# A change to a kernel

A Trainium2 kernel in raw Bass. Each change is traced through the code before it is run; then its result is given, and at the end why.

## The inputs

The reference program's inputs, by name, type and shape:

~~~text
x: float32 [4, 512, 256]
cond_256: float32 [4, 64]
L0_cond_Wqkv: float32 [768, 256]
L0_cond_bqkv: float32 [768]
L0_cond_Wout: float32 [256, 256]
L0_cond_bout: float32 [256]
L0_cond_Wc1: float32 [256, 320]
L0_cond_bc1: float32 [256]
L0_cond_Wc2: float32 [16, 256]
L0_cond_bc2: float32 [16]
L0_cond_We1: float32 [256, 64]
L0_cond_be1: float32 [256]
L0_cond_We2: float32 [256, 256]
L0_cond_be2: float32 [256]
L0_cond_ln_g: float32 [256]
L0_cond_ln_b: float32 [256]
L1_cond_q_right: float32 [4, 64]
L1_cond_spectral_gate: float32 [1, 1, 1, 64]
~~~

## The kernel

This version passes the check below. Parts that the changes do not touch are left out, as marked.

~~~python
from contextlib import ExitStack
import concourse.bass as bass
from concourse import mybir
ALU = mybir.AluOpType
ACT = mybir.ActivationFunctionType
AX_X = mybir.AxisListType.X
F32 = mybir.dt.float32
F32R = mybir.dt.float32r
P = 128
B, S, E = 4, 512, 256
H, HD, CD = 16, 16, 64
KT = E // P
IT = S // P
HG = 4
G = H // HG
GF = HG * HD
VW = 32
# ... lines 18 to 21 left out
TERMS = 3
MAX_ROW = TERMS * HD
HALF = P // 2
PAIRS = H // 2
K_LO, Q_LO = 0, 2
PER = G * IT * 2
GS = IT * 2
STEPS = B * PER
RING = 6
SMAX = 3
def pair_of(s):
    b, r = divmod(s, PER)
    return b, r // GS, s % IT, r % GS // IT
def step_of(b, g, j, pp):
    return PER * b + GS * g + IT * pp + j
def av_step(n):
    return GS * (n // IT) + IT + 1 + n % IT
AHEAD = 6
# ... lines 40 to 45 stand in the diff
TILE_PLACES = {0: (FIRST, LAST), 5: (FIRST, LAST), 6: (MIDDLE,), 7: (FIRST, LAST), 8: (LAST,), 10: (FIRST, LAST),
               11: (LAST,), 12: (MIDDLE, LAST), 13: (MIDDLE, LAST)}
def smax_at(s):
    if s < len(FIRST_TILES):
        u = AHEAD + sum(FIRST_TILES[:s])
        return range(u, u + FIRST_TILES[s])
    return range(s + LEAD, min(s + LEAD + 1, STEPS))
def smax_of(u):
# ... lines 54 to 83 stand in the diff
def job_rank(job):
    return JOB_AT[job], job[0] not in FIRST_JOBS or job[1] > 0, RANK.index(job[0])
JOB_ORDER = sorted(JOB_AT, key=job_rank)
LAST_OUT = STEPS - GS + 1
LAST_OUT_STEPS = {LAST_OUT + i: i for i in range(IT)}
# ... lines 89 to 97 stand in the diff
        k = job_bank(job)
        bank[job], before[job], last[k] = k, last[k], job
    return bank, before, last[1]
JOB_BANK, JOB_BEFORE, LAST_IN_1 = job_banks()
X_HIGH = {7: [(1, 0)], 8: [(1, 1)], **{PER * (b - 2) + 14 + 4 * k: [(b, k)] for b in range(2, B) for k in range(KT)}}
def filled_before(job):
    return sum(JOB_BANK[other] == JOB_BANK[job] for other in JOB_ORDER[:JOB_ORDER.index(job)])
# ... lines 105 to 116 left out
def wait(eng, sem, value):
    if value > 0:
        eng.wait_ge(sem, value)
def build(nc, x, xT, wqkT, wvcT, wdir, wc2T, we2T, woutT, w64, rows, frows, cols, pe_table, identity, ones, out):
    with ExitStack() as ctx:
        def sb(name, shape, dt=F32):
            return ctx.enter_context(nc.sbuf_tensor(name, shape, dt))
        def sem(name):
            return ctx.enter_context(nc.semaphore(name))
# ... lines 126 to 137 left out
        ident = sb("ident", [P, P])
# ... lines 139 to 142 left out
        qk_f = sb("qk_f", [P, 2, S])
        qk_hi = sb("qk_hi", [P, 2, S], F32R)
        qk_lo = sb("qk_lo", [P, 2, S], F32R)
        stack = sb("stack", [P, 2, PAIRS, S], F32R)
        vals = sb("vals", [P, IT, H, VW])
        hT = sb("hT", [P, KT, S])
# ... lines 149 to 156 stand in the diff
        v_sum = sb("v_sum", [P, 2, E])
        o_raw = sb("o_raw", [P, S])
        den = sb("den", [P, IT, HG])
        rden = sb("rden", [P, IT, HG])
        o_tok = sb("o_tok", [P, IT, E])
        y = sb("y", [P, 2, IT, E])
# ... lines 163 to 190 left out
        smax_all = ctx.enter_context(nc.psum_tensor("smax_ps", [P, SMAX, S], F32))
        st_all = ctx.enter_context(nc.psum_tensor("st_ps", [P, 2, S], F32))
        o_ps = ctx.enter_context(nc.psum_tensor("o_ps", [P, S], F32))
        job_ps = [ctx.enter_context(nc.psum_tensor(f"job_ps{i}", [P, S], F32)) for i in range(2)] + [o_ps]
        def st_banks(s):
            return smax_all[:, 1:3] if st_pair(s) else st_all[:, :, :]
        def direct_bank(pp, side):
            return ((st_all[:, 0], st_all[:, 1]), (o_ps[:, :], st_all[:, 0]))[pp][side]
        def last_out_bank(i):
            return smax_all[:, 0] if i < 2 else job_ps[1][:, :]
        scratch = nc.dram_tensor("qk_scratch", (2, 2, TERMS, P, S), F32, kind="Internal").ap()
        fa_rows = nc.dram_tensor("fa_rows", (B, S), F32, kind="Internal").ap()
        ones_copy = nc.dram_tensor("ones_copy", (1, (PAIRS - GP) * S), F32, kind="Internal").ap()
        ld_col, ld_wqk, ld_wvc, ld_w64, ld_row = map(
            sem, ("ld_col", "ld_wqk", "ld_wvc", "ld_w64", "ld_row"))
        ld_frow = sem("ld_frow")
        ld_we2, ld_wc2, ld_ident, ld_pe, ld_wo = map(sem, ("ld_we2", "ld_wc2", "ld_ident", "ld_pe", "ld_wo"))
        ld_ones = sem("ld_ones")
# ... lines 209 to 222 stand in the diff
        v_new_done, v_ready, v_blank = sem("v_new_done"), sem("v_ready"), sem("v_blank")
        v_pairs_done, v_sum_done = sem("v_pairs_done"), sem("v_sum_done")
        h_ready, zs_done, ez_done, coh_done = map(sem, ("h_ready", "zs_done", "ez_done", "coh_done"))
        last_out_filled = sem("last_out_filled")
        norm_step, fvec_done, oT_ready = sem("norm_step"), sem("fvec_done"), sem("oT_ready")
        y_done, out_ready = sem("y_done"), sem("out_ready")
        out_stored = [sem(f"out_stored{n}") for n in range(2)]
        pool_step = sem("pool_step")
        map_spread, amap_done, wf_done = sem("map_spread"), sem("amap_done"), sem("wf_done")
        hE_done, fld_done, fpair_done, frecip_done = map(sem, ("hE_done", "fld_done", "fpair_done", "frecip_done"))
        fdev_done, fsq_done = sem("fdev_done"), sem("fsq_done")
        fpairT_done, fmax_done, fexp_done, fatt_done = map(
            sem, ("fpairT_done", "fmax_done", "fexp_done", "fatt_done"))
        fa_written, fa_loaded = sem("fa_written"), sem("fa_loaded")
        QK = ("q0", "k0", "q1", "k1")
        def read_out(job, b):
# ... lines 239 to 249 stand in the diff
                "amap": (amap_done, n + 1), "field_pair": (fpairT_done, 1), "field_logits": (fexp_done, 1),
            }[job.rstrip("01234567")]
        def job_due(job, b, s):
            return JOB_AT.get((job, b)) == s
        def filled(eng, job, b):
# ... lines 255 to 262 stand in the diff
            sp.dma_start(w_dir[:, 0], wdir[0]).then_inc(ld_wdir[0], 16)
            sp.dma_start(col[:, :], cols).then_inc(ld_col, 16)
            sp.dma_start(w_dir[:, 1], wdir[1]).then_inc(ld_wdir[1], 16)
            sp.dma_start(ident[:, :], identity).then_inc(ld_ident, 16)
            sp.dma_start(ones_copy, ones).then_inc(ld_ones, 16)
            sp.dma_start(w_raw[:, :, 2 * E:4 * E],
# ... lines 269 to 273 left out
            for a in range(2):
                at = a * HALF + MAX_ROW
                sp.dma_start(stack[at:at + 1, 1, GP:PAIRS].bitcast(F32),
                             ones_copy.rearrange("o (n s) -> o n s", s=S)).then_inc(ones_filled, 16)
            def load_x(b):
                wait(sp, x_lo_done, b)
# ... lines 280 to 283 left out
            def load_tokens(b):
                wait(sp, y_done, b)
                sp.dma_start(x_tok[:, :, :], x.rearrange("b (i p) e -> b p i e", p=P)[b]).then_inc(ld_tok, 16)
            def write_hi(b, n, side):
                if b:
                    for g in (2 * n, 2 * n + 1):
                        wait(sp, stack_loaded[g], 32 * (b if g else b - 1))
                sp.wait_ge(qk_hi_done, 4 * b + 2 * n + side + 1)
                dst = scratch[n, side].rearrange("t p s -> p t s")
                dst = dst[:, 1:3] if side else dst[:, 0:2]
                sp.dma_start(dst, rows_of(b, n)[1][:, side].bitcast(F32).unsqueeze(1).to_broadcast([P, 2, S])
                             ).then_inc(qk_written, 16)
            def write_lo(b, n, side):
                sp.wait_ge(qk_lo_done, 4 * b + 2 * n + side + 1)
                sp.dma_start(scratch[n, side, K_LO if side else Q_LO],
                             rows_of(b, n)[2][:, side].bitcast(F32)).then_inc(qk_written, 16)
            def read_stack(b, g):
                wait(sp, st_filled, 2 * (PER * (b - 1) + GS * (g + 1)) if b else 0)
                sp.wait_ge(qk_written, 64 * (2 * b + g // 2 + 1))
                for a in range(2):
                    first = g % 2 * HG + 2 * a
                    src = scratch[g // 2].rearrange("a t (r h) s -> (t r) a h s", h=P // HD)
                    sp.dma_start(stack[a * HALF:a * HALF + MAX_ROW, :, 2 * g:2 * g + 2, :].bitcast(F32),
# ... lines 307 to 312 stand in the diff
                wait(sp, oT_ready, KT * b)
                sp.dma_start(fa_now[:, :], fa_rows[b:b + 1].to_broadcast([P, S])).then_inc(fa_loaded, 16)
            def store(b, half):
                sp.wait_ge(out_ready, IT * b + 2 * half + 2)
# ... lines 317 to 330 stand in the diff
            sp.dma_start(frow[:, :], frows.to_broadcast([B, FROW_END])).then_inc(ld_frow, 16)
            load_maxima(2)
            read_stack(0, 3)
            sp.dma_start(wo[:, :, :], woutT.rearrange("(k p) n -> p k n", p=P)).then_inc(ld_wo, 16)
            sp.dma_start(pe_tab[:, :], pe_table).then_inc(ld_pe, 16)
            load_maxima(3)
            load_tokens(0)
            load_maxima(4)
            load_x(2)
            write_hi(1, 0, 0)
            write_lo(1, 0, 0)
            write_hi(1, 0, 1)
            write_lo(1, 0, 1)
            load_maxima(5)
            read_stack(1, 0)
            read_stack(1, 1)
            load_maxima(6)
            write_hi(1, 1, 0)
            write_lo(1, 1, 0)
            write_hi(1, 1, 1)
            write_lo(1, 1, 1)
            load_maxima(7)
            read_stack(1, 2)
            load_maxima(8)
# ... lines 355 to 358 left out
            for b in range(1, B):
                more = b < B - 1
                load_maxima(BP * b + 1)
# ... lines 362 to 364 left out
                load_maxima(BP * b + 2)
                if more:
                    write_hi(b + 1, 0, 0)
                    write_lo(b + 1, 0, 0)
                    write_hi(b + 1, 0, 1)
                    write_lo(b + 1, 0, 1)
                load_maxima(BP * b + 3)
# ... lines 372 to 375 left out
                load_maxima(BP * b + 4)
                if b >= 2:
                    store(b - 2, 1)
                if more:
                    write_hi(b + 1, 1, 0)
                    write_lo(b + 1, 1, 0)
                    write_hi(b + 1, 1, 1)
                    write_lo(b + 1, 1, 1)
                load_maxima(BP * b + 5)
                if more:
                    read_stack(b + 1, 1)
                load_maxima(BP * b + 6)
                load_maxima(BP * b + 7)
# ... lines 389 to 393 left out
                else:
                    load_maxima(BP * b + 8)
# ... lines 396 to 400 left out
        def _(pool):
            count = [0]
            def chain(ins):
                ins.then_inc(pool_step, 1)
# ... lines 405 to 427 left out
            def sum_values(b):
                pool.wait_ge(v_new_done, 2 * (b + 1))
                wait(pool, fvec_done, b)
# ... lines 431 to 433 left out
            def values(b, g):
                pool.wait_ge(v_new_done, 2 * (b + 1))
                wait(pool, av_done, IT * (G * (b - 1) + g + 1) if b else 0)
# ... lines 437 to 440 left out
            def y_parts(dst, tmp, src, n):
                d4 = dst.rearrange("p i (c d) -> p i c d", c=4)
# ... lines 443 to 452 left out
            def y_product(b, k):
                if k == 0:
                    wait(pool, out_stored[b % 2], 32 * (b // 2))
                dst, a, s = y_parts(y[:, b % 2], tmp, x_tok[:, :, :], IT)[k]
                chain(nc.gpsimd.tensor_tensor(dst, a, s, ALU.mult))
            def y_sum(b, k):
                ins = nc.gpsimd.tensor_tensor(y[:, b % 2], y[:, b % 2], tmp, ALU.add)
                if k == 3:
                    ins.then_inc(y_done, 1)
                    pool.wait_ge(y_done, b + 1)
                else:
                    chain(ins)
# ... lines 465 to 489 left out
            for k in range(4):
                dst = q_prod if k else q_map
                chain(nc.gpsimd.tensor_tensor(dst[:, :, :], quat[:, 0, k].unsqueeze(2).to_broadcast([CD, 4, 4]),
# ... lines 493 to 497 left out
            pool.wait_ge(ld_ident, 16)
            nc.gpsimd.tensor_tensor(prod[0:CD].rearrange("d c k e -> d (c k) e"),
                                    ident[0:CD, 0:CD].unsqueeze(1).to_broadcast([CD, 16, CD]),
# ... lines 501 to 570 left out
        def _(act):
            def x_high(b):
                for k in range(KT):
                    act.wait_ge(ld_x_first[k], 16)
                nc.scalar.activation(x_hi[:, b % 2], x_raw[:, :, :], ACT.Copy).then_inc(x_hi_done, 2)
            def x_high_half(b, k):
                act.wait_ge(ld_x, 16 * b)
                wait(act, h_ready, KT * (b - 1))
                wait(act, v_new_done, 2 * (b - 1))
                nc.scalar.activation(x_hi[:, b % 2, k], x_raw[:, k], ACT.Copy).then_inc(x_hi_done, 1)
            def w_high(loaded, value, c0, c1):
                act.wait_ge(loaded, value)
                nc.scalar.activation(w_hi[:, :, c0:c1], w_raw[:, :, c0:c1], ACT.Copy).then_inc(w_hi_done, 1)
            def direct_high(pp, side):
                act.wait_ge(dir_filled, 2 * pp + side + 1)
                n = 2 * pp + side
                nc.scalar.activation(stack[:, side, pp, :], direct_bank(pp, side), ACT.Identity,
                                     scale=col[:, COL_LOW + side:COL_LOW + side + 1],
                                     bias=col[:, COL_DIR_LOW + n:COL_DIR_LOW + n + 1]).then_inc(dir_hi_done, 1)
            def qk_first(n, side):
                ps = filled(act, QK[2 * n + side], 0)
                m = COL_BQK + 2 * side + n
                nc.scalar.activation(rows_of(0, n)[1][:, side, :], ps[:, :], ACT.Identity,
                                     bias=col[:, m:m + 1]).then_inc(qk_hi_done, 1)
                qk_plain(0, n, side)
            def qk_plain(b, n, side):
                ps = filled(act, QK[2 * n + side], b)[:, :]
                if b:
                    act.wait_ge(qk_lo_done, 4 * b + 2 * n + side - 1)
# ... lines 600 to 617 stand in the diff
                    act.wait_ge(hE_done, 4)
                nc.scalar.activation(hT[:, blk, :], ps[:, :], ACT.Tanh,
                                     bias=percond[:, b, blk:blk + 1]).then_inc(h_ready, 1)
            def coherence_rows(b, ps):
                nc.scalar.activation(zs[:, :], ps, ACT.Identity,
                                     bias=col[:, COL_BC2:COL_BC2 + 1]).then_inc(zs_done, 1)
            def field_sums(b, ps):
                wait(act, oT_ready, KT * b)
                nc.scalar.activation(fvec[:, :], ps[:, 0:KT], ACT.Copy).then_inc(fvec_done, 1)
            def coherence_exp(b, ps):
                wait(act, coh_done, b)
                z4 = ps.rearrange("p (i w) -> p i w", w=VW)
                nc.scalar.activation(ez[:, :, :], z4[:, :, 0:H], ACT.Exp, scale=-1.0).then_inc(ez_done, 1)
            def attention_out(b, g):
                act.wait_ge(av_done, IT * (G * b + g + 1))
                wait(act, norm_step, 3 * (G * b + g))
                nc.scalar.activation(o_raw[:, :], o_ps[:, :], ACT.Copy).then_inc(o_raw_done, 1)
            def map_rows(n):
                ps = filled(act, f"amap{n}", 0)
                nc.scalar.activation(amap[:, 2 * n:2 * n + 2].rearrange("p c k d -> p (c k d)"), ps[:, :],
                                     ACT.Copy).then_inc(amap_done, 1)
            def field_rows():
                ps = filled(act, "field_pre", 0)
                nc.scalar.activation(fld[:, 0, :], ps[0:B, 0:E], ACT.Copy, accum_out=fstat[:, 0:1]).then_inc(fld_done, 1)
# ... lines 642 to 644 left out
            def field_turned():
                ps = filled(act, "field_pair", 0)
                nc.scalar.activation(fpairT[:, :], ps[:, 0:B], ACT.Copy).then_inc(fpairT_done, 1)
            def field_exp():
                ps = filled(act, "field_logits", 0)
# ... lines 650 to 652 left out
            def exponentials(s):
                act.wait_ge(st_filled, 2 * (s + 1))
                if s >= RING:
                    b, g, j, _ = pair_of(s - RING)
                    act.wait_ge(av_done, IT * (G * b + g) + j + 1)
                nc.scalar.activation(probs[:, s % RING].rearrange("p a s -> p (a s)"),
                                     st_banks(s).rearrange("p a s -> p (a s)"), ACT.Exp,
# ... lines 660 to 670 stand in the diff
                        if job_due(f"amap{n}", b, s):
                            map_rows(n)
                    if job_due("field_pre", b, s):
                        field_rows()
                    if job_due("field_pair", b, s):
                        field_turned()
                    if job_due("field_logits", b, s):
                        field_exp()
                    for n in range(2):
                        for side in range(2):
                            if job_due(QK[2 * n + side], b, s):
# ... lines 682 to 685 left out
                    for blk in range(KT):
                        if job_due(f"coh{blk}", b, s):
# ... lines 688 to 692 left out
            act.wait_ge(warm_set, 1)
            nc.scalar.activation(zs[0:1, 0:1], warm[0:1, 0:1], ACT.Exp)
            x_high(0)
            act.wait_ge(ld_col, 16)
            direct_high(0, 0)
            direct_high(0, 1)
            w_high(ld_wqk, 16, 0, 2 * E)
            direct_high(1, 0)
            w_high(ld_wvc, 16, 2 * E, 4 * E)
# ... lines 702 to 710 stand in the diff
                exponentials(s)
                if s:
                    read_jobs(s - 1)
                for b, k in X_HIGH.get(s, ()):
                    x_high_half(b, k)
                for n in range(G * B):
# ... lines 717 to 725 stand in the diff
        @block.vector
        def _(dve):
            def direct_low(pp, side):
                ps = direct_bank(pp, side)
                n = 2 * pp + side
                dve.wait_ge(dir_hi_done, n + 1)
                nc.vector.scalar_tensor_tensor(out=stack[:, side, pp, :], in0=ps,
                                               scalar=col[:, COL_DIR + n:COL_DIR + n + 1],
                                               in1=stack[:, side, pp, :].bitcast(F32),
                                               op0=ALU.add, op1=ALU.subtract).then_inc(dir_lo_done, 1)
            def values(b, half):
                ps = filled(dve, f"v{half}", b)
                if half == 0:
                    wait(dve, v_ready, G * b)
                    wait(dve, v_sum_done, b)
                if b == 0:
                    dve.wait_ge(ld_row, 16)
                nc.vector.tensor_tensor(
                    v_new[:, 2 * half:2 * half + 2, :], ps[:, :].rearrange("p (i e) -> p i e", i=2),
                    row[:, ROW_BV:ROW_BV + E].unsqueeze(1).to_broadcast([P, 2, E]), ALU.add).then_inc(v_new_done, 1)
            def coherence(b):
                dve.wait_ge(ez_done, b + 1)
                nc.vector.tensor_scalar(coh[:, :, :], ez[:, :, :], COH_EPS / (1.0 - FI), (1.0 + COH_EPS) / (1.0 - FI),
                                        ALU.mult, ALU.add).then_inc(coh_done, 1)
            def normalise(b, g):
                ps = filled(dve, f"tokens{g}", b)
# ... lines 752 to 763 left out
            def attention_back(b, blk):
                ps = filled(dve, f"back{blk}", b)
                dve.wait_ge(fvec_done, b + 1)
# ... lines 767 to 769 left out
            def output(b, i):
                ps = filled(dve, f"out{i}", b)
# ... lines 772 to 774 left out
            def last_output(half):
                dve.wait_ge(last_out_filled, half + 1)
                dve.wait_ge(y_done, B)
                dst = y[:, (B - 1) % 2, 2 * half:2 * half + 2, :]
                nc.vector.tensor_tensor(dst, last_out_bank(2 * half).rearrange("p (i e) -> p i e", i=2), dst,
                                        ALU.add).then_inc(out_ready, 2)
            def reduce_scores(u):
                b, g, pp, i = smax_of(u)
                for a in range(2):
# ... lines 784 to 791 stand in the diff
                    nc.vector.tensor_scalar(percond[:, :, blk], ps[:, blk * B:(blk + 1) * B],
                                            col[:, COL_BC1 + blk:COL_BC1 + blk + 1], None, ALU.add).then_inc(hE_done, 1)
                    nc.vector.tensor_scalar(hE[:, blk, :], ps[:, (KT + blk) * B:(KT + blk + 1) * B],
                                            col[:, COL_BE1 + blk:COL_BE1 + blk + 1], 0.0,
                                            ALU.add, ALU.max).then_inc(hE_done, 1)
            def read_jobs(s):
                for b in range(B):
                    for g in range(G):
                        if job_due(f"tokens{g}", b, s):
# ... lines 801 to 803 left out
                    for blk in range(KT):
                        if job_due(f"back{blk}", b, s):
                            attention_back(b, blk)
                    if job_due("field_logits", b, s):
                        ps = filled(dve, "field_logits", 0)
                        nc.vector.tensor_reduce(fstat[:, 5:6], ps[0:B, :], AX_X, ALU.max,
                                                negate=True).then_inc(fmax_done, 1)
                    for i in range(IT):
                        if job_due(f"out{i}", b, s):
                            output(b, i)
                    for half in range(2):
# ... lines 815 to 820 stand in the diff
            dve.wait_ge(ld_col, 16)
            direct_low(0, 0)
            direct_low(0, 1)
            for u in range(IT):
                reduce_scores(u)
            direct_low(1, 0)
# ... lines 827 to 830 left out
            for s in range(STEPS):
                read_jobs(s - 1)
                if s == JOB_AT["field_logits", 0] + 2:
# ... lines 834 to 842 left out
        def _(pe):
            def claim(job, b):
                if JOB_BEFORE[job, b] is None:
                    wait(pe, dir_lo_done, 3 if JOB_BANK[job, b] == 2 else 0)
                else:
                    pe.wait_ge(*read_out(*JOB_BEFORE[job, b]))
                return job_ps[JOB_BANK[job, b]], job_filled[JOB_BANK[job, b]]
            def split_product(out_ap, stat, mov, part):
                for n in part:
                    k, a, c = ((0, 0, 0), (1, 0, 0), (0, 0, 1), (1, 0, 1), (0, 1, 0), (1, 1, 0))[n]
                    ins = nc.tensor.matmul(out_ap, stat(a, k), mov(c, k), start=(n == 0), stop=(n == 3 * KT - 1))
                return ins
            w = (w_hi, w_lo)
            xs = (x_hi, x_lo)
            def project(job, b, part=range(3 * KT)):
                if part[0] == 0:
                    claim(job, b)
                k = JOB_BANK[job, b]
                ps, done = job_ps[k], job_filled[k]
                kind, n = job[:-1], int(job[-1])
# ... lines 863 to 868 left out
                if kind == "v":
                    for tile in range(2):
                        i = 2 * n + tile
                        ins = split_product(ps[:, tile * E:(tile + 1) * E],
                                            lambda a, k: xs[a][:, b % 2, k, i * P:(i + 1) * P],
                                            lambda c, k: w[c][:, k, 2 * E:3 * E], part)
                else:
                    c0 = {"q": 0, "k": E, "coh": 3 * E}[kind] + n * P
                    ins = split_product(ps[:, :], lambda a, k: w[a][:, k, c0:c0 + P],
                                        lambda c, k: xs[c][:, b % 2, k, :], part)
                if part[-1] == 3 * KT - 1:
                    ins.then_inc(done, 1)
            def direct(pp, side, k):
                if k == 0:
                    pe.wait_ge(ld_wdir[pp], 16)
                    wait(pe, dir_lo_done, 1 if pp and side else 0)
                if pp == side == 0:
                    pe.wait_ge(ld_x_first[k], 16)
                ins = nc.tensor.matmul(direct_bank(pp, side), w_dir[:, pp, side, k], x_raw[:, k, :], start=(k == 0),
                                       stop=(k == KT - 1))
                if k == KT - 1:
                    ins.then_inc(dir_filled, 1)
            def coherence_rows(b, ps):
                pe.wait_ge(h_ready, KT * (b + 1))
                if b == 0:
                    pe.wait_ge(ld_wc2, 16)
                for k in range(KT):
                    for i in range(IT):
                        ins = nc.tensor.matmul(ps[i * VW:(i + 1) * VW, :], wc2[:, k, :], hT[:, k, i * P:(i + 1) * P],
                                               start=(k == 0), stop=(k == KT - 1))
                return ins
            def coherence_turned(b, ps):
                pe.wait_ge(zs_done, b + 1)
                return nc.tensor.transpose(ps, zs[:, :], ident[:, :])
            def field_out(b, ps):
                pe.wait_ge(v_sum_done, b + 1)
                for blk in range(KT):
# ... lines 906 to 925 stand in the diff
                for i in range(IT):
                    ins = nc.tensor.transpose(ps[:, i * P:(i + 1) * P], o_raw[:, i * P:(i + 1) * P], ident[:, :])
                ins.then_inc(done, 1)
            def by_features(b, blk):
                ps, done = claim(f"back{blk}", b)
                pe.wait_ge(norm_step, 3 * (G * b + 2 * blk + 2))
                for i in range(IT):
                    ins = nc.tensor.transpose(ps[:, i * P:(i + 1) * P], o_tok[:, i, blk * P:(blk + 1) * P], ident[:, :])
                ins.then_inc(done, 1)
            def output(b, i):
                ps, done = claim(f"out{i}", b)
# ... lines 937 to 939 left out
                for k in range(KT):
                    ins = nc.tensor.matmul(ps[:, 0:E], oT[:, b % 2, k, i * P:(i + 1) * P], wf[:, k, :],
                                           start=(k == 0), stop=(k == KT - 1))
                ins.then_inc(done, 1)
            def last_output(i, k):
                if k == 0 and i == 0:
                    pe.wait_ge(oT_ready, KT * (B - 1) + 1)
                    pe.wait_ge(smax_reduced, 2 * STEPS)
# ... lines 948 to 951 left out
                at = i % 2 * E
                ins = nc.tensor.matmul(last_out_bank(i)[:, at:at + E], oT[:, (B - 1) % 2, k, i * P:(i + 1) * P], wf[:, k, :],
                                       start=(k == 0 and i % 2 == 0), stop=(k == 1 and i % 2 == 1))
                if k == 1 and i % 2 == 1:
                    ins.then_inc(last_out_filled, 1)
            def conditions():
                ps, done = claim("cond", 0)
                pe.wait_ge(ld_w64, 16)
                for n, c0 in enumerate((W64_C1, W64_C1 + P, W64_E1, W64_E1 + P)):
                    ins = nc.tensor.matmul(ps[:, n * B:(n + 1) * B], c64[:, c0:c0 + P], c64[:, W64_COND:W64_COND + B],
                                           start=True, stop=True)
                ins.then_inc(done, 1)
            def map_rows(n):
                ps, done = claim(f"amap{n}", 0)
                pe.wait_ge(map_spread, 1)
                nc.tensor.matmul(ps[:, :], n_ones[:, :], prod[0:CD, 2 * n:2 * n + 2].rearrange("d c k e -> d (c k e)"),
                                 start=True, stop=True).then_inc(done, 1)
            def field_rows():
                ps, done = claim("field_pre", 0)
# ... lines 971 to 975 left out
                ins = nc.tensor.matmul(ps[0:B, 0:E], n_ones[0:1, 0:B], frow[0:1, FROW_BE2:FROW_BE2 + E], start=False,
                                       stop=True)
                ins.then_inc(done, 1)
            def field_turned():
                ps, done = claim("field_pair", 0)
                pe.wait_ge(fpair_done, 1)
                nc.tensor.transpose(ps[:, 0:B], fpair[:, :], ident[0:B, 0:B]).then_inc(done, 1)
            def field_logits():
                ps, done = claim("field_logits", 0)
                pe.wait_ge(fpairT_done, 1)
                pe.wait_ge(ld_pe, 16)
                nc.tensor.matmul(ps[0:B, :], fpairT[:, :], pe_tab[:, :], start=True, stop=True).then_inc(done, 1)
            def scores_for_max(u):
                b, g, pp, i = smax_of(u)
                if b == 0 and g == 0:
                    pe.wait_ge(dir_lo_done, 2 * (pp + 1))
                elif u % GS == 0:
                    pe.wait_ge(stack_loaded[g], 32 * (b + 1 if g else b))
                wait(pe, smax_reduced, 2 * u + 2 - SMAX)
                for a in range(2):
                    at = a * HALF
                    nc.tensor.matmul(smax_all[:, (2 * u + a) % SMAX], stack[at:at + MAX_ROW, 0, 2 * g + pp, i * P:(i + 1) * P],
                                     stack[at:at + MAX_ROW, 1, 2 * g + pp, :],
                                     start=True, stop=True).then_inc(smax_filled, 1)
# ... lines 1000 to 1006 stand in the diff
                if s == WIDE + 1:
                    pe.wait_ge(smax_reduced, 2 * STEPS)
                banks = st_banks(s)
                if s == 0:
                    pe.wait_ge(dir_lo_done, 4)
                for a in range(2):
                    at = a * HALF
                    nc.tensor.matmul(banks[:, a], stack[at:at + MAX_ROW + 1, 1, 2 * g + pp, j * P:(j + 1) * P],
                                     stack[at:at + MAX_ROW + 1, 0, 2 * g + pp, :],
                                     start=True, stop=True).then_inc(st_filled, 1)
            def weigh_values(n):
                b, g, j = n // (G * IT), n // IT % G, n % IT
                pe.wait_ge(exp_done, step_of(b, g, j, 1) + 1)
                if j == 0:
                    if n == 0:
                        pe.wait_ge(v_blank, 2)
                        pe.wait_ge(*read_out("v1", 0))
                    pe.wait_ge(v_ready, G * b + g + 1)
                    wait(pe, norm_step, 3 * (G * b + g))
                for h in range(HG):
                    a, pp = divmod(h, 2)
                    ins = nc.tensor.matmul(o_ps[h * VW:(h + 1) * VW, :], vals[:, j, HG * g + h, :],
                                           probs[:, step_of(b, g, j, pp) % RING, a, :], start=(j == 0),
                                           stop=(j == IT - 1))
                ins.then_inc(av_done, 1)
            def first_jobs(s):
                for job in ("v0", "v1", "coh0", "coh1"):
# ... lines 1034 to 1043 stand in the diff
                            by_tokens(b, g)
# ... lines 1045 to 1053 stand in the diff
                if job_due("field_pre", 0, s):
                    field_rows()
                for n in range(2):
                    if job_due(f"amap{n}", 0, s):
                        map_rows(n)
                if job_due("field_pair", 0, s):
                    field_turned()
                if job_due("field_logits", 0, s):
                    field_logits()
                for b in range(B):
                    for i in range(IT):
                        if job_due(f"out{i}", b, s):
                            output(b, i)
                for b in range(1, B):
                    for job in QK + ("v0", "v1", "coh0", "coh1"):
                        if job_due(job, b, s):
                            project(job, b)
            def tiles_at(s, place):
                places = TILE_PLACES.get(s, (FIRST,))
# ... lines 1073 to 1075 left out
            def stay_warm(times):
                pe.wait_ge(exp_done, STEPS)
                for _ in range(times):
                    nc.tensor.matmul(st_all[:, 0, 0:P], warm[:, 0:P], warm[:, 0:P], start=True, stop=True)
            pe.wait_ge(warm_set, 1)
# ... lines 1081 to 1089 left out
            project("q0", 0, range(2 * KT))
            scores_for_max(1)
            project("k0", 0, range(2 * KT))
            scores_for_max(2)
            project("q0", 0, range(2 * KT, 3 * KT))
            project("k0", 0, range(2 * KT, 3 * KT))
# ... lines 1096 to 1102 stand in the diff
            scores_for_max(5)
            conditions()
            for s in range(STEPS):
                scores(s)
                tiles_at(s, FIRST)
                for n in range(B * G * IT):
                    if av_step(n) == s:
# ... lines 1110 to 1123 left out
def kernel(x, cond_256, L0_cond_Wqkv, L0_cond_bqkv, L0_cond_Wout, L0_cond_bout, L0_cond_Wc1, L0_cond_bc1,
# ... lines 1125 to 1146 left out
    def direct(a):
        a = a[:2 * E].reshape(2, H, HD, -1)
        placed = zeros(2, 2, 2, HALF, a.shape[-1])
# ... lines 1150 to 1154 left out
    direct_bias = direct(bqkv).reshape(2, 2, 2, HALF)
    direct_bias[:, 1, :, MAX_ROW] = 1.0
    is_low = zeros(2, 2, HALF)
# ... lines 1158 to 1173 left out
    arrays = {name: np.ascontiguousarray(a) for name, a in arrays.items()}
    nc = bacc.Bacc("TRN2", target_bir_lowering=False, num_devices=1)
    aps = [nc.dram_tensor(name, a.shape, F32, kind="ExternalInput").ap() for name, a in arrays.items()]
# ... lines 1177 to 1179 left out
~~~

## The check

Each version is built for the chip and then run in the instruction-level simulator with its race detector on. The run must end, and the outputs must be finite and agree with the reference within bounds. A version can fail by a data race, a semaphore race, a deadlock, NaN or inf, wrong values, a read of memory that it has not written, or a refusal by the build. The simulator fills memory that was never written with NaN and refuses most reads of bytes that still belong to an earlier tile.

## Change 1, to the kernel above

~~~diff
--- before.py
+++ after.py
@@ -40,6 +40,8 @@
 FIRST_TILES = (2, 0, 0, 1, 1, 2, 1, 2, 1, 1, 2, 1, 2, 2, 0)
 LEAD = AHEAD + sum(FIRST_TILES) - len(FIRST_TILES)
 GP = 2
+TURN = 32
+MAX_PARTS = 16 * (P // TURN)
 BP = G * GP
 WARM = 4
 FIRST, MIDDLE, LAST = range(3)
@@ -54,30 +56,28 @@
     b, r = divmod(u, PER)
     return b, r // GS, r % GS // IT, r % IT
 JOB_STEP = {"q0": 1 - PER, "k0": 4 - PER, "q1": 9 - PER, "k1": 12 - PER, "v0": 17 - PER, "v1": 20 - PER,
-            "coh0": 25 - PER, "coh1": 28 - PER, **{f"max{r}": IT * r - 5 for r in range(BP)},
+            "coh0": 25 - PER, "coh1": 28 - PER, "z": 3, "zT": 7, "field": 19,
             "tokens0": 11, "tokens1": 19, "tokens2": 27, "tokens3": PER + 3, "back0": 27, "back1": PER + 11,
             "out0": PER + 18, "out1": PER + 26, "out2": PER + 34, "out3": PER + 42}
-JOB_STEP_OF = {0: {"q0": -4, "k0": -3, "q1": -2, "k1": -1, "cond": -1, "v0": 0, "max1": 1, "v1": 1, "coh0": 2,
-                   "coh1": 3, "max2": 6, "z": 5, "amap0": 6, "max3": 9, "amap1": 10, "max4": 12, "field_pre": 13,
+JOB_STEP_OF = {0: {"q0": -4, "k0": -3, "q1": -2, "k1": -1, "cond": -1, "v0": 0, "v1": 1, "coh0": 2,
+                   "coh1": 3, "z": 5, "amap0": 6, "zT": 9, "amap1": 10, "field_pre": 13,
                    "field_pair": 21, "field_logits": 24, "back0": 35},
                1: {"q0": 10 - PER, "k0": 12 - PER, "q1": 17 - PER, "k1": 18 - PER, "v0": 20 - PER, "coh0": 25 - PER,
                    "v1": 26 - PER, "coh1": 28 - PER},
                B - 2: {"back1": PER + 9, "out0": PER + 12, "out1": PER + 17, "out2": PER + 18, "out3": PER + 20},
                B - 1: {"back0": 22}}
 FIRST_JOBS = ("v0", "v1", "coh0", "coh1")
-RANK = ["cond", *(f"max{r}" for r in range(BP)), "tokens0", "tokens1", "tokens2", "tokens3", "back0", "back1", "z",
+RANK = ["cond", "z", "zT", "field", "tokens0", "tokens1", "tokens2", "tokens3", "back0", "back1",
         "field_pre", "amap0", "amap1", "field_pair", "field_logits", "out0", "out1", "out2", "out3",
         "q0", "k0", "q1", "k1", "v0", "v1", "coh0", "coh1"]
 BANK_OF = {("cond", 0): 2, ("k0", 0): 1, ("k1", 0): 1, ("v1", 0): 2, ("coh1", 0): 1,
-           ("z", 0): 1, ("field_pre", 0): 1, ("max2", 0): 1, ("max3", 0): 0, ("max4", 0): 1, ("amap1", 0): 1, ("field_pair", 0): 1, ("field_logits", 0): 1,
+           ("z", 0): 1, ("field_pre", 0): 1, ("zT", 0): 0, ("amap1", 0): 1, ("field_pair", 0): 1, ("field_logits", 0): 1,
            ("k1", 1): 1, ("v1", 1): 1, ("back1", B - 1): 0}
-def with_maxima(b):
-    return {"zT": 3, "field": 6} if b == 0 else {"z": 2, "zT": 3, "field": 6}
 def job_steps():
     when = {}
     for b in range(B):
         for name, t in {**JOB_STEP, **JOB_STEP_OF.get(b, {})}.items():
-            if not (b == 0 and name == "max0") and not (b == B - 1 and name.startswith("out")):
+            if not (b == B - 1 and name.startswith("out")):
                 when[name, b] = PER * b + t
     return when
 JOB_AT = job_steps()
@@ -89,9 +89,7 @@
 WIDE = STEPS - LEAD + 2
 def job_bank(job):
     name = job[0].rstrip("01234567")
-    if name == "max":
-        return BANK_OF.get(job, int(job[0][-1]) % 2)
-    return BANK_OF.get(job, {"tokens": 2, "back": 1, "out": 1}.get(name, 0))
+    return BANK_OF.get(job, {"tokens": 2, "back": 1, "out": 1, "zT": 1}.get(name, 0))
 def job_banks():
     bank, before, last = {}, {}, {0: None, 1: None, 2: None}
     for job in JOB_ORDER:
@@ -149,8 +147,8 @@
         zs = sb("zs", [P, P])
         ez = sb("ez", [P, IT, H])
         coh = sb("coh", [P, IT, H])
-        maxima = sb("maxima", [P, 4, 2 * IT])
-        max_rows = sb("max_rows", [2 * IT, P], F32R)
+        maxima = sb("maxima", [P, 4, TURN])
+        max_rows = sb("max_rows", [P, 2, TURN])
         warm = sb("warm", [P, E])
         probs = sb("probs", [P, RING, 2, S])
         v_new = sb("v_new", [P, IT, E])
@@ -209,14 +207,13 @@
         ld_wdir = [sem(f"ld_wdir{pp}") for pp in range(2)]
         ld_x, ld_tok = sem("ld_x"), sem("ld_tok")
         ld_x_first = [sem(f"ld_x_first{k}") for k in range(KT)]
-        maxA_filled = sem("maxA_filled")
         w_hi_done, w_lo_done, x_hi_done, x_lo_done = map(sem, ("w_hi_done", "w_lo_done", "x_hi_done", "x_lo_done"))
         dir_filled, dir_hi_done, dir_lo_done = map(sem, ("dir_filled", "dir_hi_done", "dir_lo_done"))
         job_filled = [sem(f"job_filled{i}") for i in range(3)]
         qk_f_done, qk_hi_done, qk_lo_done, qk_written = map(
             sem, ("qk_f_done", "qk_hi_done", "qk_lo_done", "qk_written"))
         stack_loaded = [sem(f"stack_loaded{g}") for g in range(G)]
-        ones_filled, warm_set = sem("ones_filled"), sem("warm_set")
+        ones_filled, warm_set, maxima_set = sem("ones_filled"), sem("warm_set"), sem("maxima_set")
         smax_filled, smax_reduced = sem("smax_filled"), sem("smax_reduced")
         max_rows_done, max_loaded = sem("max_rows_done"), sem("max_loaded")
         st_filled, exp_done, av_done, o_raw_done = map(sem, ("st_filled", "exp_done", "av_done", "o_raw_done"))
@@ -239,11 +236,8 @@
             n = int(job[-1]) if job[-1].isdigit() else 0
             if job in QK:
                 return qk_f_done, 4 * b + QK.index(job) + 1
-            for beside, r in with_maxima(b).items():
-                if job == f"max{r}":
-                    return {"z": zs_done, "zT": ez_done, "field": fvec_done}[beside], b + 1
             return {
-                "v": (v_new_done, 2 * b + n + 1), "max": (max_rows_done, BP * b + n + 1),
+                "v": (v_new_done, 2 * b + n + 1), "zT": (ez_done, b + 1), "field": (fvec_done, b + 1),
                 "coh": (h_ready, KT * b + n + 1), "z": (zs_done, b + 1),
                 "tokens": (norm_step, 3 * (G * b + n) + 3), "back": (oT_ready, KT * b + n + 1),
                 "out": (out_ready, IT * b + n + 1), "cond": (hE_done, 4), "field_pre": (fld_done, 1),
@@ -255,8 +249,9 @@
             eng.wait_ge(job_filled[JOB_BANK[job, b]], filled_before((job, b)) + 1)
             return job_ps[JOB_BANK[job, b]]
         def maxima_to_stack(eng, p):
-            eng.dma_start(stack[MAX_ROW::HALF, 0, p % BP, :].bitcast(F32).rearrange("a (i p) -> a i p", p=P),
-                          max_rows[:, :].bitcast(F32)).then_inc(max_loaded, 16)
+            for k in range(P // TURN):
+                dst = stack[MAX_ROW::HALF, 0, p % BP, :].bitcast(F32).rearrange("a (i k q) -> a i k q", i=IT, q=TURN)
+                eng.dma_start(dst[:, :, k, :], max_rows[k * TURN:k * TURN + 2 * IT, p % 2, :]).then_inc(max_loaded, 16)
         block = ctx.enter_context(nc.Block())
         @block.sync
         def _(sp):
@@ -307,6 +302,7 @@
                                  src[:, :, first:first + 2, :]).then_inc(stack_loaded[g], 16)
             def load_maxima(p):
                 sp.wait_ge(max_rows_done, p + 1)
+                wait(sp, max_loaded, MAX_PARTS * p)
                 wait(sp, st_filled, 2 * IT * (p - BP + 1))
                 maxima_to_stack(sp, p)
             def load_field(b):
@@ -317,14 +313,17 @@
                 dst = out.rearrange("b (i p) e -> b p i e", p=P)[b]
                 sp.dma_start(dst[:, 2 * half:2 * half + 2, :],
                              y[:, b % 2, 2 * half:2 * half + 2, :]).then_inc(out_stored[b % 2], 16)
-            for side in range(2):
-                write_hi(0, 0, side)
-                write_lo(0, 0, side)
+            write_hi(0, 0, 0)
+            write_lo(0, 0, 0)
+            write_hi(0, 0, 1)
+            load_maxima(0)
+            write_lo(0, 0, 1)
             read_stack(0, 1)
             for side in range(2):
                 write_hi(0, 1, side)
                 write_lo(0, 1, side)
-            sp.wait_ge(max_loaded, 16 * 2)
+            load_maxima(1)
+            sp.wait_ge(max_loaded, MAX_PARTS * 2)
             read_stack(0, 2)
             load_x(1)
             sp.dma_start(we2[:, :, :], we2T.rearrange("(k p) n -> p k n", p=P)).then_inc(ld_we2, 16)
@@ -600,18 +599,6 @@
                 m = COL_BQK + 2 * side + n
                 nc.scalar.activation(rows_of(b, n)[0][:, side, :], ps, ACT.Identity,
                                      bias=col[:, m:m + 1]).then_inc(qk_f_done, 1)
-            def max_row(b, r):
-                p = BP * b + r
-                if p == 0:
-                    act.wait_ge(maxA_filled, 1)
-                    ps = st_all[:, 1]
-                else:
-                    ps = filled(act, f"max{r}", b)
-                wait(act, max_loaded, 16 * p)
-                nc.scalar.activation(max_rows[:, :], ps[0:2 * IT, 0:P], ACT.Copy, scale=-1.0).then_inc(max_rows_done, 1)
-                for beside, at in with_maxima(b).items():
-                    if r == at:
-                        {"z": coherence_rows, "zT": coherence_exp, "field": field_sums}[beside](b, ps[:, P:2 * P])
             def coherence_hidden(b, blk):
                 ps = filled(act, f"coh{blk}", b)
                 if b == 0:
@@ -660,11 +647,12 @@
                                      scale=SCALE).then_inc(exp_done, 1)
             def read_small(s):
                 for b in range(B):
-                    for r in range(BP):
-                        if job_due(f"max{r}", b, s):
-                            max_row(b, r)
                     if job_due("z", b, s):
                         coherence_rows(b, filled(act, "z", b)[:, 0:P])
+                    if job_due("zT", b, s):
+                        coherence_exp(b, filled(act, "zT", b)[:, 0:P])
+                    if job_due("field", b, s):
+                        field_sums(b, filled(act, "field", b))
             def read_jobs(s):
                 for b in range(B):
                     for n in range(2):
@@ -702,9 +690,6 @@
             qk_first(0, 0)
             qk_first(0, 1)
             direct_high(1, 1)
-            max_row(0, 0)
-            act.wait_ge(max_rows_done, 1)
-            maxima_to_stack(act, 0)
             qk_first(1, 0)
             qk_first(1, 1)
             for s in range(STEPS):
@@ -717,9 +702,6 @@
                     if av_step(IT * n + 3) == s:
                         attention_out(n // G, n % G)
                 read_small(s)
-                if s == JOB_AT["max1", 0]:
-                    act.wait_ge(max_rows_done, 2)
-                    maxima_to_stack(act, 1)
                 if s == JOB_AT["field_pre", 0] + 3:
                     field_squares()
             attention_out(B - 1, G - 1)
@@ -784,8 +766,13 @@
                     v = 2 * u + a
                     at = a * IT + i
                     dve.wait_ge(smax_filled, 2 * u + 2)
-                    nc.vector.tensor_reduce(maxima[:, u // IT % 4, at:at + 1], smax_all[:, v % SMAX], AX_X,
-                                            ALU.max).then_inc(smax_reduced, 1)
+                    nc.vector.tensor_reduce(maxima[:, u // IT % 4, at:at + 1].bitcast(F32R), smax_all[:, v % SMAX], AX_X,
+                                            ALU.max, negate=True).then_inc(smax_reduced, 1)
+                if i == IT - 1:
+                    p = u // IT
+                    dve.wait_ge(smax_reduced, 2 * IT * (p + 1))
+                    wait(dve, max_loaded, MAX_PARTS * (p - 1))
+                    nc.vector.transpose(max_rows[:, p % 2, :], maxima[:, p % 4, :]).then_inc(max_rows_done, 1)
             def condition():
                 ps = filled(dve, "cond", 0)
                 for blk in range(KT):
@@ -815,6 +802,8 @@
                         if job_due(f"v{half}", b, s):
                             values(b, half)
             nc.vector.memset(warm[:, :], 1.0).then_inc(warm_set, 1)
+            nc.vector.memset(maxima[:, :, :], 0.0).then_inc(maxima_set, 1)
+            dve.wait_ge(maxima_set, 1)
             dve.wait_ge(x_hi_done, 2)
             nc.vector.tensor_tensor(x_lo[:, 0], x_raw[:, :, :], x_hi[:, 0].bitcast(F32),
                                     ALU.subtract).then_inc(x_lo_done, 1)
@@ -906,20 +895,9 @@
                     ins = nc.tensor.matmul(ps[:, blk:blk + 1], v_sum[:, 0, blk * P:(blk + 1) * P],
                                            vals[:, 0, 0, HD:HD + 1], start=True, stop=True)
                 return ins
-            def maxima_rows(b, r):
-                p = BP * b + r
-                if p == 0:
-                    pe.wait_ge(dir_lo_done, 2)
-                    pe.wait_ge(ld_ident, 16)
-                    ps, done = st_all[:, 1], maxA_filled
-                else:
-                    ps, done = claim(f"max{r}", b)
-                pe.wait_ge(smax_reduced, 2 * IT * (p + 1))
-                ins = nc.tensor.transpose(ps[0:2 * IT, 0:P], maxima[:, p % 4, :], ident[:, :])
-                for beside, at in with_maxima(b).items():
-                    if r == at:
-                        ins = {"z": coherence_rows, "zT": coherence_turned, "field": field_out}[beside](b, ps[:, P:2 * P])
-                ins.then_inc(done, 1)
+            def narrow(job, products, b):
+                ps, done = claim(job, b)
+                products(b, ps[:, 0:P]).then_inc(done, 1)
             def by_tokens(b, g):
                 ps, done = claim(f"tokens{g}", b)
                 pe.wait_ge(o_raw_done, G * b + g + 1)
@@ -1000,7 +978,7 @@
             def scores(s):
                 b, g, j, pp = pair_of(s)
                 if j == 0:
-                    pe.wait_ge(max_loaded, 16 * (s // IT + 1))
+                    pe.wait_ge(max_loaded, MAX_PARTS * (s // IT + 1))
                 if s == GS:
                     pe.wait_ge(ones_filled, 32)
                 wait(pe, exp_done, st_before(s) + 1)
@@ -1034,10 +1012,10 @@
                     if job_due(job, 0, s):
                         project(job, 0)
             def small_jobs(s):
-                for b in range(B):
-                    for r in range(BP):
-                        if job_due(f"max{r}", b, s):
-                            maxima_rows(b, r)
+                for job, products in ("z", coherence_rows), ("zT", coherence_turned), ("field", field_out):
+                    for b in range(B):
+                        if job_due(job, b, s):
+                            narrow(job, products, b)
                 for b in range(B):
                     for g in range(G):
                         if job_due(f"tokens{g}", b, s):
@@ -1045,9 +1023,6 @@
                     for blk in range(KT):
                         if job_due(f"back{blk}", b, s):
                             by_features(b, blk)
-                if job_due("z", 0, s):
-                    ps, done = claim("z", 0)
-                    coherence_rows(0, ps[:, 0:P]).then_inc(done, 1)
             def jobs(s):
                 first_jobs(s)
                 small_jobs(s)
@@ -1096,7 +1071,6 @@
             scores_for_max(3)
             direct(1, 1, 0)
             direct(1, 1, 1)
-            maxima_rows(0, 0)
             project("q1", 0)
             scores_for_max(4)
             project("k1", 0)
~~~

### Trace

1. The hunks, in order.
- Constants: adds `TURN = 32` and `MAX_PARTS = 16 * (128 // 32) = 64`.
- Job tables: the `max*` jobs go. `z`, `zT` and `field` become ordinary jobs. `RANK`, `BANK_OF` and `job_bank` follow.
- SBUF: `maxima` goes from [128,4,8] to [128,4,32] and `max_rows` becomes F32 [128,2,32].
- Semaphores: `maxA_filled` goes, `maxima_set` comes.
- `read_out`: `zT` and `field` map to `ez_done` and `fvec_done`.
- `maxima_to_stack`: four DMAs, 64 counts per pair row.
- SP: `load_maxima` gains a wait on `max_loaded`, and loads 0 and 1 move here from ACT.
- ACT: `max_row` and its two DMA issues go; `read_small` reads the three small jobs.
- DVE: the reduce negates and writes F32R, a transpose per four tiles is added, and a memset.
- PE: `maxima_rows` goes, `narrow` comes, and the `scores` wait scales to 64.

2. Data layout. Is the 32x32 transpose the layout the DMA expects? The Trainium skill's VectorE page says the DVE transpose works on independent 32x32 blocks. Input [128,32] is four blocks down the partitions, so `max_rows[32k+c, p%2, q] = maxima[32k+q, p%4, c]`. Column c is `a * IT + i`, 0 to 7. The DMA for k reads partitions 32k..32k+7 and writes `dst[:, :, k, :]`, shape [2,4,32], at token i*128+32k+q. Source row a*4+i matches. For k=3 the rows are 96..103. The destination partitions are 48 and 112. The layout closes.

3. Sign, rounding, initial bytes. The removed ACT copy had `scale=-1.0`; the reduce now has `negate=True`, the form `fmax` already uses. `max_rows` was F32R by ACT; now the reduce output is `.bitcast(F32R)` and the transpose and DMA move words. Columns 8..31 are zero from `memset(maxima[:, :, :], 0.0)`, followed by `dve.wait_ge(maxima_set, 1)`. No unwritten byte is read. Whether the builder objects to a max reduce into F32R is not shown; a max does not accumulate, but some risk stays. The reduce reads PSUM and the transpose is SBUF to SBUF, both legal placements for VectorE.

4. Same-engine dependency. VectorE needs a semaphore between the reduce and the transpose, since the skill warns that DRAIN is no visibility fence. `dve.wait_ge(smax_reduced, 2 * IT * (p + 1))`: for p=0, u=3 gives 8 increments and the wait is 8; for p=31, 256 and 256. Closed.

5. Reuse of `max_rows`, two slots. The transpose for p waits for `64 * (p - 1)`, meaning loads 0..p-2. Can other DMAs meet that count? `wait(sp, max_loaded, MAX_PARTS * p)` precedes load p, so load p-1 issues only once 64(p-1) is full. Every threshold is a whole sum: p=2 waits 64, p=5 waits 256, p=31 waits 1920. PE waits 64(p+1), also exact. No mixed count. `maxima` slot p%4: the wait at the end of p-1 covers loads through p-3, hence transpose p-4.

6. Can the DVE wait deadlock? `sum(FIRST_TILES)` is 18, so LEAD = 6+18-15 = 9. Tile u=4p+3 comes in PE step 4p-6 in steady state. `scores(4p-8)` already waited for load p-2, so the DVE wait is satisfied by then. Early trips: p=2 is u=11 at step 5, load 0 needed by scores(0). p=3 is u=15 at step 8, load 1 needed by scores(4). p=4 at step 11, load 2 by scores(8). p=5 at step 13, load 3 by scores(12). Closed. Tile u=7 (p=1) is issued at step 0, before scores(4).

7. Is SP's order safe for loads 0 and 1? Load 0 sits behind `write_hi(0,0,0)`, `write_lo(0,0,0)` and `write_hi(0,0,1)`, needing `qk_hi_done` 2 and `qk_lo_done` 1. ACT produces the high parts in `qk_first(0,0)` and `qk_first(0,1)`, before the step loop. Load 1 follows all four low parts, and `qk_first(1,1)` is also before the loop. The writers of `qk_lo_done` are left out; their inputs are prologue products, so no printed line makes them need scores(0) or scores(4). A residual risk stays there. Later loads keep their queue places, and the old ACT wait on `16 * p` at step 4p-5 demanded load p-1, stricter than the new one.

8. The stack row under loads 0 and 1. `direct_high` and `direct_low` write all partitions of `stack[:, side, pp, :]`, row 48 included. Load 0 waits for `max_rows_done` 1, after DVE's `direct_low(0, 0)`. Load 1 waits for tile 7; PE's pp=1 tiles waited `dir_lo_done` 4. Both DMAs land after those writes. Later, `st_filled >= 8(p-7)` guards the old row's readers.

9. Banks and job order. For b>=1, z was beside max2 (step 3, bank 0), zT beside max3 (7, bank 1), field beside max6 (19, bank 0). The new entries give the same: `z` 3 bank 0, `"zT": 1` at 7, `field` 19 bank 0. For b=0: z step 5 bank 1, zT step 9 bank 0, field step 19 bank 0, also as before. PE issues z, zT, field, tokens, back, then `field_pre`, `amap`, matching `RANK`, so `filled_before` counts agree. Bank 0 around zT(0): amap0 at 6, zT at 9, q0 of batch 1 at 10, which claims on `ez_done` 1 from `read_small(9)`. No cycle.

10. Waits that left with `maxima_rows`.
- `dir_lo_done` 2: `scores_for_max` and `scores(0)` (value 4) have their own.
- `ld_ident` 16: this was PE's wait before using `ident`. The first PE use is now `coherence_turned(0)` at step 9, which waits only for `zs_done`. `by_tokens` shows none either. Is it a race with the DMA of `ident`? Pool does `pool.wait_ge(ld_ident, 16)` and then builds `prod` from `ident`; PE's `map_rows(0)` at step 6 does `pe.wait_ge(map_spread, 1)` before multiplying `prod`. The increment of `map_spread` is left out, but it must follow the writing of `prod`. That orders the load before step 9.
- `smax_reduced` 256 at step 119: the wide banks have `s == WIDE + 1` (122) with the same wait, and `last_output` has its own. `st_pair` is left out; the guard's place marks its first wide use.
- `st_all[:, 1]` loses its extra reader; scores(0) still waits `dir_lo_done` 4.

11. Small readers. `narrow` passes `ps[:, 0:P]`; `coherence_rows` writes [32,128] blocks, the transpose [128,128], `field_out` columns 0..1. `field_sums` reads `ps[:, 0:KT]`. `zs` is overwritten only after PE's next z fill, which follows the earlier transpose in PE order. `oT_ready` at KT*b is due by PER*b+11, before field at PER*b+19.

12. Weighing. No certain fault was found. The riskiest new access is PE's read of `ident` at step 9, closed by `pe.wait_ge(map_spread, 1)` at step 6 through Pool's `ld_ident` wait. Next come load 0's place behind the left-out low writers and the F32R reduce output. The forecast is a pass.

Verdict before the run: it passes the check (chance of passing: 84 in 100).

### Result

The version passed the check.

## Why change 1 passed

A near version failed with a semaphore race:

~~~text
SemaphoreRace: SP (I-119) increments semaphore 142:max_loaded from 256 to 272 and is not ordered after PE (I-2467)'s wait for it >= 256, which can be met by SP (I-113) (incremented it to 208), SP (I-114) (incremented it to 224), SP (I-115) (incremented it to 240), SP (I-116) (incremented it to 256) and also by SP (I-114) (incremented it to 224), SP (I-115) (incremented it to 240), SP (I-116) (incremented it to 256) and this update: on hardware the wait may pass after either.
~~~

From that version to this one:

~~~diff
--- before.py
+++ after.py
@@ -303,4 +303,5 @@
             def load_maxima(p):
                 sp.wait_ge(max_rows_done, p + 1)
+                wait(sp, max_loaded, MAX_PARTS * p)
                 wait(sp, st_filled, 2 * IT * (p - BP + 1))
                 maxima_to_stack(sp, p)
~~~

The easiest place to break is the shared count `max_loaded`. In the old kernel `wait(act, max_loaded, 16 * p)` came before the `max_rows_done` increment of p, so load p could not issue until load p-1 had landed.

That wait left with `max_row`. The new `wait(dve, max_loaded, MAX_PARTS * (p - 1))` protects the two slots of `max_rows`, but guarantees only loads 0 to p-2. Loads p-1 and p could therefore be in flight together.

The near version shows the result. PE's wait for 256 is `MAX_PARTS * (s // IT + 1)` with `s // IT` = 3, meaning loads 0 to 3. I-113 to I-116 raise the count from 192 to 256, likely the four DMAs of load 3. I-119, 256 to 272, is likely the first of load 4. Its 16 could replace those of I-113, so PE could pass before load 3 is whole.

`wait(sp, max_loaded, MAX_PARTS * p)` makes SP see 256 before load 4 issues. The message gives the checker's rule. The Trainium skill's DMA page gives the cause on the chip: two DMAs in flight on one semaphore can fill each other's count. No chip run is shown: not run.

The trace in hindsight. Step 5 decided it: it quoted SP's new wait and drew "No mixed count", which the near version's message bears out. Step 12 instead ranked PE's read of `ident` as riskiest.

Step 7 is false in "Later loads keep their queue places, and the old ACT wait on `16 * p` at step 4p-5": for p = 2, 3, 4 the jobs stood at steps 6, 9, 12, while 4p-5 gives 3, 7, 11. Its comparison, that the old wait demanded load p-1, holds.

Step 7 on the `qk_lo_done` writers and step 10 on the increment of `map_spread` rested on left-out lines. The pass settles for the checker that neither fails, and that the build accepts the max reduce into F32R.

To carry over. When a change splits a DMA into several on one counting semaphore and moves the wait that kept successive groups apart, check that each group is issued only after the full count of the one before, or after every wait for that count; a slot-reuse wait that lags by one group does not do this.
